# A change to a kernel

A Trainium2 kernel in raw Bass. Each change is traced through the code before it is run; then its result is given, and at the end why.

## The reference

~~~python
import numpy as np
import jax
import jax.numpy as jnp
def _softmax(x, axis=-1):
    return jax.nn.softmax(x, axis=axis)
def _gelu(x):
    return jax.nn.gelu(x, approximate=True)
def _silu(x):
    return jax.nn.silu(x)
def _sigmoid(x):
    return jax.nn.sigmoid(x)
def _layernorm(x, axis=-1, eps=1e-05):
    m = jnp.mean(x, axis=axis, keepdims=True)
    v = jnp.var(x, axis=axis, keepdims=True)
    return (x - m) / jnp.sqrt(v + eps)
def _scatter_add(tgt, idx, src, axis=0):
    return tgt.at[idx].add(src)
def _segment_sum(src, seg, n):
    return jax.ops.segment_sum(src, seg, n)
kernel_name = 'mk_gnn_ffn_d1_gnn_r16_9a5b85'
def setup_inputs(seed: int=0):
    np.random.seed(seed)
    _w = jnp.asarray
    def _rec_inputs():
        import jax
        import jax.numpy as jnp
        _gk = jax.random.key(seed)
        x = -0.0003713 + 1 * jax.random.normal(jax.random.fold_in(_gk, 1), (3125, 256), jnp.float32)
        _s = jax.random.randint(jax.random.fold_in(_gk, 2), (50000,), 0, 3125, jnp.int32)
        _d = jax.random.randint(jax.random.fold_in(_gk, 3), (50000,), 0, 3125, jnp.int32)
        _loop = jnp.arange(3125, dtype=jnp.int32)
        src = jnp.concatenate([_s, _d, _loop])
        dst = jnp.concatenate([_d, _s, _loop])
        _o = jnp.argsort(dst, stable=True)
        src = src[_o]
        dst = dst[_o]
        return (x, src, dst)
    x, src, dst = _rec_inputs()
    def _L0_gnn_setup():
        import jax, jax.numpy as jnp
        import numpy as np
        N_NODES = 3125
        N_EDGES = 50000
        D_IN = 256
        D_HID = 256
        D_OUT = 256
        GAMMA = 0.0
        K_STEPS = 6
        def _spmm(h, src, dst, inv_deg):
            msg = h[src]
            agg = jax.ops.segment_sum(msg, dst, num_segments=h.shape[0])
            return agg * inv_deg[:, None]
        def _linear_diffusion(h, src, dst, gamma=GAMMA, k=K_STEPS):
            n = h.shape[0]
            deg = jax.ops.segment_sum(jnp.ones((src.shape[0],), h.dtype), dst, num_segments=n)
            inv_deg = 1.0 / jnp.clip(deg, 1.0)
            out = h
            term = h
            for i in range(1, k + 1):
                term = (_spmm(term, src, dst, inv_deg) + gamma * term) / float(i)
                out = out + term
            return out
        key = jax.random.key(seed)
        ks = jax.random.split(key, 8)
        h = jax.random.normal(ks[0], (N_NODES, D_IN), dtype=jnp.float32)
        src = jax.random.randint(ks[1], (N_EDGES,), 0, N_NODES, dtype=jnp.int64)
        dst = jax.random.randint(ks[2], (N_EDGES,), 0, N_NODES, dtype=jnp.int64)
        s_in = 1.0 / np.sqrt(D_IN)
        s_hid = 1.0 / np.sqrt(D_HID)
        W_in = jax.random.uniform(ks[3], (D_HID, D_IN), jnp.float32, -s_in, s_in)
        b_in = jax.random.uniform(ks[4], (D_HID,), jnp.float32, -s_in, s_in)
        W_out = jax.random.uniform(ks[5], (D_OUT, D_HID), jnp.float32, -s_hid, s_hid)
        b_out = jax.random.uniform(ks[6], (D_OUT,), jnp.float32, -s_hid, s_hid)
        return {'h': h, 'src': src, 'dst': dst, 'W_in': W_in, 'b_in': b_in, 'W_out': W_out, 'b_out': b_out}
    _L0_gnn_all = _L0_gnn_setup()
    _L0_gnn_in = {k: v for k, v in _L0_gnn_all.items() if k in ('W_in', 'b_in', 'W_out', 'b_out')}
    del _L0_gnn_all
    def _L0_ffn_setup():
        import jax, jax.numpy as jnp
        import numpy as np
        E = 8
        K = 2
        D = 256
        H = 512
        DOUT = 256
        EPS = 1e-05
        key = jax.random.key(seed)
        ks = jax.random.split(key, 9)
        s = 0.02
        return {'x': jax.random.normal(ks[0], (4, 512, D), jnp.float32), 'gamma': 1.0 + 0.05 * jax.random.normal(ks[1], (D,), jnp.float32), 'beta': 0.05 * jax.random.normal(ks[2], (D,), jnp.float32), 'Wr': 0.01 * jax.random.normal(ks[3], (D, E), jnp.float32), 'br': jnp.zeros((E,), jnp.float32), 'W1': s * jax.random.normal(ks[4], (E, D, H), jnp.float32), 'b1': s * jax.random.normal(ks[5], (E, H), jnp.float32), 'W2': s * jax.random.normal(ks[6], (E, H, DOUT), jnp.float32), 'b2': s * jax.random.normal(ks[7], (E, DOUT), jnp.float32)}
    _L0_ffn_all = _L0_ffn_setup()
    _L0_ffn_in = {k: v for k, v in _L0_ffn_all.items() if k in ('gamma', 'beta', 'Wr', 'br', 'W1', 'b1', 'W2', 'b2')}
    del _L0_ffn_all
    return {'x': x, 'src': src, 'dst': dst, 'L0_gnn_W_in': _L0_gnn_in['W_in'], 'L0_gnn_b_in': _L0_gnn_in['b_in'], 'L0_gnn_W_out': _L0_gnn_in['W_out'], 'L0_gnn_b_out': _L0_gnn_in['b_out'], 'L0_ffn_gamma': _L0_ffn_in['gamma'], 'L0_ffn_beta': _L0_ffn_in['beta'], 'L0_ffn_Wr': _L0_ffn_in['Wr'], 'L0_ffn_br': _L0_ffn_in['br'], 'L0_ffn_W1': _L0_ffn_in['W1'], 'L0_ffn_b1': _L0_ffn_in['b1'], 'L0_ffn_W2': _L0_ffn_in['W2'], 'L0_ffn_b2': _L0_ffn_in['b2']}
def reference(x, src, dst, L0_gnn_W_in, L0_gnn_b_in, L0_gnn_W_out, L0_gnn_b_out, L0_ffn_gamma, L0_ffn_beta, L0_ffn_Wr, L0_ffn_br, L0_ffn_W1, L0_ffn_b1, L0_ffn_W2, L0_ffn_b2):
    import jax
    import jax.numpy as jnp
    def _L0_gnn_ref(h, src, dst, W_in, b_in, W_out, b_out):
        import jax, jax.numpy as jnp
        import numpy as np
        N_NODES = 3125
        N_EDGES = 50000
        D_IN = 256
        D_HID = 256
        D_OUT = 256
        GAMMA = 0.0
        K_STEPS = 6
        def _spmm(h, src, dst, inv_deg):
            msg = h[src]
            agg = jax.ops.segment_sum(msg, dst, num_segments=h.shape[0])
            return agg * inv_deg[:, None]
        def _linear_diffusion(h, src, dst, gamma=GAMMA, k=K_STEPS):
            n = h.shape[0]
            deg = jax.ops.segment_sum(jnp.ones((src.shape[0],), h.dtype), dst, num_segments=n)
            inv_deg = 1.0 / jnp.clip(deg, 1.0)
            out = h
            term = h
            for i in range(1, k + 1):
                term = (_spmm(term, src, dst, inv_deg) + gamma * term) / float(i)
                out = out + term
            return out
        x = h @ W_in.T + b_in
        x = jax.nn.silu(x)
        x = _linear_diffusion(x, src, dst)
        x = x @ W_out.T + b_out
        return x
    def _L0_ffn_ref(x, gamma, beta, Wr, br, W1, b1, W2, b2):
        import jax, jax.numpy as jnp
        import numpy as np
        E = 8
        K = 2
        D = 256
        H = 512
        DOUT = 256
        EPS = 1e-05
        mu = jnp.mean(x, axis=-1, keepdims=True)
        var = jnp.mean(jnp.square(x - mu), axis=-1, keepdims=True)
        xn = (x - mu) * jax.lax.rsqrt(var + EPS) * gamma + beta
        logits = jnp.einsum('bsd,de->bse', xn, Wr) + br
        top_vals, top_idx = jax.lax.top_k(logits, K)
        w = jax.nn.softmax(top_vals, axis=-1)
        w_full = jnp.einsum('bsk,bske->bse', w, jax.nn.one_hot(top_idx, E, dtype=w.dtype))
        y = jnp.zeros(x.shape[:-1] + (DOUT,), x.dtype)
        for e in range(E):
            h = jax.nn.gelu(jnp.einsum('bsd,dh->bsh', xn, W1[e]) + b1[e], approximate=False)
            y_e = jnp.einsum('bsh,hd->bsd', h, W2[e]) + b2[e]
            y = y + y_e * w_full[..., e, None]
        return y
    x = x + _L0_gnn_ref(_layernorm(x, axis=-1), src, dst, L0_gnn_W_in, L0_gnn_b_in, L0_gnn_W_out, L0_gnn_b_out)
    x = x + _L0_ffn_ref(_layernorm(x, axis=-1)[None], L0_ffn_gamma, L0_ffn_beta, L0_ffn_Wr, L0_ffn_br, L0_ffn_W1, L0_ffn_b1, L0_ffn_W2, L0_ffn_b2)[0]
    return x
_drawn_inputs = setup_inputs
def setup_inputs(seed=0):
    import zlib
    import numpy as np
    out = dict(_drawn_inputs(seed))
    spreads = {'L0_ffn_br': (0.0, 0.1)}
    factors = {'L0_ffn_gamma': 6.525, 'L0_ffn_beta': 5.26, 'L0_ffn_b1': 8.0, 'L0_ffn_b2': 4.369}
    for name, (base, spread) in spreads.items():
        noise = np.random.default_rng([zlib.crc32(name.encode()), seed]).standard_normal(out[name].shape)
        drawn = base * np.exp(spread * noise) if base else spread * noise
        out[name] = jnp.asarray(drawn.astype(out[name].dtype))
    for name, factor in factors.items():
        out[name] = (out[name] * factor).astype(out[name].dtype)
    return out
~~~

## The kernel

This version passes the check below. Parts that the changes do not touch are left out, as marked.

~~~python
from contextlib import ExitStack
import concourse.bass as bass
from concourse import mybir
F32 = mybir.dt.float32
F16 = mybir.dt.float16
I32 = mybir.dt.int32
I16 = mybir.dt.int16
ALU = mybir.AluOpType
ACT = mybir.ActivationFunctionType
AX = mybir.AxisListType
ROUND = 1.5 * 2.0**23
def gnn_ffn(nc, x, src, dst, edges, W_inT, b_in, W_outT, b_out, gamma, beta, Wr, br, W1, b1, W2, b2, out):
    N, D = x.shape
    E = src.shape[0]
    NP = 125
    T = N // NP
    DK = D // 128
    WIN = 5
# ... lines 19 to 25 left out
    STEPS = 6
# ... lines 27 to 29 left out
    NB = T // WIN
# ... lines 31 to 34 left out
    NE, _, H = W1.shape
    HK = H // 128
    TOP = 2
# ... lines 38 to 40 left out
    FT = (TOP * N + NE * 127) // 128
    TA = 15
    FA = (TOP * TA * NP - NE * 127 + 127) // 128
    FB = FT - FA
# ... lines 45 to 47 left out
    FU = 8
    FR = 4
# ... lines 50 to 52 left out
    HX = 25
    HX_EVERY = 2
    assert N % HX == 0 and T + 1 + HX * HX_EVERY <= 3 * T + 1
    assert FT % FR == 0 and FU < FA - 8
    EU = 5
# ... lines 58 to 67 stand in the diff
    h_dram = nc.dram_tensor("h_dram", (N, D), F32, kind="Internal").ap()
    hx_dram = nc.dram_tensor("hx_dram", (N, D), F32, kind="Internal").ap()
    w16_dram = nc.dram_tensor("w16_dram", (NE * 2 * 128, 2 * WP * D), F16, kind="Internal").ap()
# ... lines 71 to 76 left out
    with ExitStack() as ctx:
        def sb(name, shape, dt):
            return ctx.enter_context(nc.sbuf_tensor(name, shape, dt))
        def sem(name):
            return ctx.enter_context(nc.semaphore(name))
        ADJ = T * T * NP
        REG = 3126
        adj = sb("adj", [128, T * REG], F16)
        v_a = sb("v_a", [128, T * 2 * D], F16)
        v_b = sb("v_b", [128, T * 2 * D], F16)
        ps = ctx.enter_context(nc.psum_tensor("ps", [128, 8, 512], F32))
        def over(buf, at, n, dt, parts=128):
            size = 4 if dt in (F32, I32) else 2
            assert at % size == 0
            v = buf[0:parts, at // 2:at // 2 + n * size // 2]
            return v if dt == F16 else v.bitcast(dt)
        def of_tile(flat, i, u, at, n):
            dt, size = flat.dtype, 2 if flat.dtype == F16 else 4
            tiles = flat.bitcast(mybir.dt.uint8).rearrange("p (i u b) -> p i u b", i=T // WIN, u=WIN)
            group = bass.ds(i, 1) if not isinstance(i, int) else slice(i, i + 1)
# ... lines 97 to 109 left out
        scale = sb("scale", [128, 2], F32)
# ... lines 111 to 182 left out
        x1 = adj[0:NP, :].bitcast(F32).rearrange("p (t r) -> p t r", t=T)[:, :, 0:D]
        XW = 2 * D
# ... lines 185 to 201 left out
        def b2_part(part):
            at = XW // 2 + EW
            return ex32[:, part, at:at + D].rearrange("p a w -> p (a w)")
# ... lines 205 to 212 left out
        fa = taker(v_a)
        ident2 = fa(128, F32)
# ... lines 215 to 226 left out
        gb_max = fa(2, F32)
# ... lines 228 to 232 left out
        sh, ih, g1, g2 = (fa(NE, F32) for _ in range(4))
        b1T = fa(NE * HK, F32)
        b1_top, b1_all = fa(NE, F32), fa(NE, F32)
        tri = fa(NP, F32, NP)
# ... lines 237 to 248 stand in the diff
        xs_r = [xs_f[0:NP, j * 2 * D:(j + 1) * 2 * D] for j in range(WIN)]
        def in_part(part):
            used = [(part * REG + XW) * 2]
# ... lines 252 to 257 left out
        p4, p19, p20, p21, p22, p23 = (in_part(part) for part in (4, 19, 20, 21, 22, 23))
        GA, GB = TOP * TA // CB, TOP * T // CB
        PA, PB = 2 * FA, 2 * FB
        def by_position(take):
            return take(128 * CB, F16, NP).rearrange("p (x c) -> p x c", c=CB)
        oh_pos_a = [by_position(p4), by_position(p4), by_position(p19)]
        oh_pos_b = oh_pos_a[0:2] + [oh_pos_a[2], over(adj, (19 * REG + XW) * 2 + 256 * CB, 128 * CB, F16, NP).rearrange("p (x c) -> p x c", c=CB),
# ... lines 265 to 284 stand in the diff
        h_lo = [fc(H, F16).rearrange("h (b s) -> h b s", b=HK) for _ in range(FR)]
# ... lines 286 to 295 stand in the diff
        node = fe(N, F32, NP).rearrange("e (t p) -> e t p", t=T)
        oh_e = [fe(PARTS[0][1] * NP, F32, NP).rearrange("e (t p) -> e t p", p=NP) for _ in range(EU)]
        rows_e = [fe(D, F32, NP) for _ in range(EU)]
# ... lines 299 to 303 left out
        h_e = fe(T * D, F32, NP).rearrange("p (t f) -> p t f", t=T)
        names = """dst_in w_in_in iotas ident_ok above_ok count_sum count_row_ok count_ok start_ok deg_ok scale_ok
# ... lines 306 to 314 stand in the diff
        x_in = [sem(f"x_in{i}") for i in range(NB)]
        early_out = [sem(f"early_out{r}") for r in range(3)]
# ... lines 317 to 324 stand in the diff
        HALVES = (slice(0, 112), slice(112, NP))
        RB = [0, 1, 2, 0, 1]
        DIGITS_AT, KEYS_AT, FIRST_AT, DEGREES_AT = 3, 3, 5, 4
        ROOTS = ((0, 2 * WIN), (2 * WIN, T))
        PRIOR = [(2, 0), (2, 0), (1, 0), (2, 1), (2, 1)]
        LAST = (STEPS - 1) * T
# ... lines 331 to 333 left out
        def uses(i, u, d):
            w = (u - d) % WIN
            group = i + (u - d - w) // WIN
            return PRIOR[w][0] * group + PRIOR[w][1]
        def need(eng, s, value):
            if not (isinstance(value, int) and value <= 0):
                eng.wait_ge(s, value)
        def loaded(table, most):
            def load(j, eng):
                _, values = nc.values_load_multi_w_load_instructions(
# ... lines 344 to 357 left out
        def rows(flat, w):
            at = w if isinstance(w, int) else None
            return flat[:, slice(at, at + 1) if at is not None else bass.ds(w, 1), :].rearrange("p a f -> p (a f)")
# ... lines 361 to 417 left out
        def _(sp):
# ... lines 419 to 485 left out
            def body(i, u, has):
                m = 5 * i + u
                n = LAST + m
                if has(0):
                    if u == 0:
# ... lines 491 to 496 stand in the diff
                    e, layer = (u - 1) // 2, (u - 1) % 2
                    part = bass.ds(WIN * i - WIN + PARTS_W[e][layer], 1)
                    if u == 1:
                        sp.wait_ge(S["tile_ps"], LAST + 5 * i)
                        for k in range(2):
                            row = b2[bass.ds(2 * i - 2 + k, 1), :].broadcast_to([128, D])
                            sp.dma_start(b2_part(bass.ds(WIN * i - WIN + PARTS_W[k][0], 1)), row).then_inc(S["b2_in"], 16)
                        sp.wait_ge(S["w16_out"], 32 * 2 * NE * 2 + 32)
                    sp.dma_start(w_both(part), w16_v[bass.ds(2 * i - 2 + e, 1), layer:layer + 1, :, :, :].rearrange("a b k n w -> k (a b n w)")
                                 ).then_inc(S["w_in"], 16)
                if has(6):
# ... lines 508 to 528 stand in the diff
            g = nc.gpsimd
            g.iota(iota_g, [[1, N // WIN]], base=0, channel_multiplier=0, allow_small_or_imprecise_dtypes=True)
# ... lines 531 to 535 left out
            g.iota(iota_x, [[1, 128], [0, SL]], base=0, channel_multiplier=0,
                   allow_small_or_imprecise_dtypes=True).then_inc(S["iotas"], 1)
# ... lines 538 to 544 left out
            def sums(n, done):
                part = slice(n * N // HX, (n + 1) * N // HX)
                rows = N // HX
# ... lines 548 to 551 left out
                g.dma_start(hx_dram[part, :], bass.AP(b_out.tensor, 0, [[0, rows], [1, D]]), accum_op=ALU.add).then_inc(S["hx_ok"], 16)
# ... lines 553 to 562 left out
            with pool.If(fast == 0):
# ... lines 564 to 598 left out
                pool.wait_ge(S["hx_ok"], 96 * HX)
            pool.wait_ge(S["term_ok"], 1)
            g.memset(ident2, 0.0)
            g.memset(ident16, 0.0)
            g.memset(ones2, 1.0)
# ... lines 604 to 610 stand in the diff
            g.affine_select(out=ident16, in_=ident16, compare_op=ALU.not_equal, fill=1.0, base=0, pattern=[[-1, 128]], channel_multiplier=1)
            g.affine_select(out=tri, in_=tri, compare_op=ALU.is_gt, fill=0.0, base=0, pattern=[[1, NP]],
                            channel_multiplier=-1).then_inc(S["pool_const"], 1)
            pool.wait_ge(S["f_const"], 80)
            def body(i, u, has):
# ... lines 616 to 618 left out
                if isinstance(i, int) and m == T - 3:
                    pool.wait_ge(S["tile_ps"], LAST + T - 2)
                    g.iota(iota_xc, [[1, 128], [0, CB]], base=0, channel_multiplier=0, allow_small_or_imprecise_dtypes=True)
                    g.iota(chunk16_a.rearrange("p n c -> p (n c)"), [[T, TOP], [1, TA]], base=0, channel_multiplier=0,
                           allow_small_or_imprecise_dtypes=True)
                    g.iota(chunk16, [[CB, T * TOP // CB], [1, CB]], base=0, channel_multiplier=0,
                           allow_small_or_imprecise_dtypes=True).then_inc(S["rt_const"], 1)
                if isinstance(i, int) and m == WIN - 1:
                    pool.wait_ge(S["b1_top_ok"], 1)
                    g.partition_all_reduce(b1_all, b1_top, 128, bass.bass_isa.ReduceOp.max).then_inc(S["b1_all_ok"], 1)
            def add_beta(w, slot):
                pool.wait_ge(S["z_ok"], w + 1)
                g.tensor_tensor(xn2[slot], xn2[slot], be_bc[0:NP, :], ALU.add).then_inc(S["xn2_ok"], 1)
# ... lines 632 to 648 stand in the diff
            add_beta(T - 4, 1)
            gather(3)
# ... lines 651 to 653 left out
            add_beta(T - 2, 3)
            gather(6)
# ... lines 656 to 667 stand in the diff
            for j in range(FA - 8, FT):
                scatter(j)
# ... lines 670 to 672 left out
        def _(act):
# ... lines 674 to 682 left out
            def roots(k):
                t0, t1 = ROOTS[k]
# ... lines 685 to 759 left out
            def step(n0, s, t0, t1):
                raw, _ = w_spare(step_dest(s))
                def tiles(i, pieces):
                    for u in range(WIN):
                        high(n0, s, i, u, u)
                        if pieces and s > 2 and u < WP:
                            act.wait_ge(piece_in[u % 2], 16 * ((s - 1) * NE + (u // 2 + 1)) + 32 * i)
                            act.wait_ge(S["w16_out"], 32 * (i * WP + u + 1) + 32 * NE * 2 * (s - 3))
                            a.activation(w_hi16[:, :], raw[u % 2], ACT.Copy,
                                         scale=sw[:, bass.ds((s - 3) * NE + 2 * i + u // 2, 1)]).then_inc(S["piece_hi"], 1)
# ... lines 770 to 781 left out
            def body(i, u, has):
                m = 5 * i + u
                n = LAST + m
                if isinstance(i, int) and m == WIN:
                    act.wait_ge(S["wsc_ok"], 2)
                if u == WIN - 1 and has(1):
                    act.wait_ge(S["ve_ok"], i + 1)
                    count = WIN - 1 if isinstance(i, int) and i == 0 else WIN
                    a.activation(sd2[:, 0:count], ve2[:, 0:count], ACT.Sqrt).then_inc(S["sd_ok"], 1)
                if has(5):
                    high_rows(m - 5, u, i - 1)
                if has(0):
                    act.wait_ge(S["tile_ps"], n + 1)
                    act.wait_ge(S["h_used"], n + 2)
                    a.activation(t_hi[0:NP, :], ps[0:NP, RB[u], 0:D], ACT.Copy,
                                 scale=cinv[0:NP, STEPS - 1, bass.ds(m, 1)]).then_inc(S["hi_ok"], 1)
# ... lines 798 to 805 stand in the diff
                a.activation(xs_r[slot][:, 0:D], xn2[slot], ACT.Copy, scale=xs_scale[0:NP, 0:1]).then_inc(S["xhi_ok"], 1)
            def transposed_rows(w, k, used, bank=None):
                act.wait_ge(S["xnT_ps"], w + 1)
                need(act, S["lg_ps"], used)
                a.activation(xnT[k], ps[:, 3 + k if bank is None else bank, 0:DK * 128].rearrange("k (b p) -> k b p", b=DK)[:, :, 0:NP], ACT.Copy).then_inc(S["xnT_ok"], 1)
            def by_partition(planes, n, tiles, done):
                act.wait_ge(S["rt_by_c"], done + 1)
                by_p = planes[:, n, 0:tiles, :]
                a.activation(by_p, by_p, ACT.Copy, scale=p_plus1[0:NP, 0:1]).then_inc(S["rt_done"], 1)
            last_step(act, body)
            act.wait_ge(S["ve_ok"], NB + 1)
            a.activation(sd3, ve3, ACT.Sqrt).then_inc(S["sd_ok"], 1)
# ... lines 818 to 822 left out
            def tile(j, e):
# ... lines 824 to 829 left out
                last.then_inc(S["gelu_ok"], 1)
            def between(j):
# ... lines 832 to 839 left out
                if j == 14:
                    by_partition(planes_b, 2, FB, GA + 2)
# ... lines 842 to 850 stand in the diff
                a.activation(xT16[j % XR], ps[:, j % 2, :].bitcast(F16)[:, 0:2 * D].rearrange("k (b s) -> k b s", b=2 * DK),
                             ACT.Copy).then_inc(S["xgT_ok"], 1)
# ... lines 853 to 855 left out
            for j in range(FT):
# ... lines 857 to 860 left out
                between(j)
                if j + 1 == FA:
# ... lines 863 to 879 stand in the diff
            dve.wait_ge(S["dst_in"], 32)
            v.tensor_scalar(key_t[0:NP, :], dst_i32[:, 0:EC].rearrange("p (j g) -> p j g", g=GRAN)[:, :, 0], 1.0 / WIN, 0.5 / WIN - 0.5,
# ... lines 882 to 886 left out
            for j in range(COARSE):
                v.tensor_scalar(above[:, j, :], iota_g[0:NP, :], key[0:NP, j:j + 1], None, ALU.is_gt).then_inc(S["above_ok"], 1)
# ... lines 889 to 900 left out
            def roots(k):
                t0, t1 = ROOTS[k]
# ... lines 903 to 1036 left out
            dve.sem_inc(S["h_used"], 2)
# ... lines 1038 to 1105 left out
            with dve.If(fast == 0):
# ... lines 1107 to 1131 left out
                v.memset(adj[:, :], 0.0)
                v.memset(v_b[:, :], 0.0)
                v.memset(cinv[:, STEPS - 1, :], 0.0)
# ... lines 1135 to 1140 stand in the diff
                v.tensor_reduce(gb_max[:, 0:1], ga_bc, AX.X, ALU.max, apply_absolute_value=True)
                v.tensor_reduce(gb_max[:, 1:2], be_bc, AX.X, ALU.max, apply_absolute_value=True)
                v.drain()
# ... lines 1144 to 1194 left out
                v.tensor_reduce(per_p[:, part, :], both[:, t0:t1, :].rearrange("p t e -> p e t"), AX.X, ALU.add).then_inc(S["cnt_in"], 1)
# ... lines 1196 to 1263 left out
            def places_b():
# ... lines 1265 to 1270 left out
                    v.drain()
                first = s_top.rearrange("p (k t) -> p k t", k=TOP)[:, :, 0:TA]
                v.tensor_tensor(first, first, s_top_a[:, 0:TOP * TA].rearrange("p (k t) -> p k t", k=TOP), ALU.min)
# ... lines 1274 to 1287 stand in the diff
                v.drain()
            def one_plane(planes, n, first, count, oh, chunk):
                def along(row, width):
# ... lines 1291 to 1295 left out
                v.tensor_tensor(by_c, by_p, along(chunk, count), ALU.mult).then_inc(S["rt_by_c"], 1)
            def experts_of(count, ends, first):
# ... lines 1298 to 1307 left out
                v.tensor_scalar(empty[:, 0:count], empty[:, 0:count], ROUND, ROUND, ALU.add, ALU.subtract)
                v.drain()
# ... lines 1310 to 1362 stand in the diff
                v.bn_aggr(mv_t, stats2)
                v.drain()
            def normalise2(w, slot, r):
# ... lines 1366 to 1368 left out
                v.tensor_tensor(xn2[slot], xn2[slot], ga_bc[0:NP, :], ALU.mult).then_inc(S["z_ok"], 1)
            def low_rows(w, slot):
                dve.wait_ge(S["xhi_ok"], w + 1)
                xs = xs_r[slot]
                v.scalar_tensor_tensor(xs[:, D:2 * D], xn2[slot], xs_scale[0:NP, 0:1], xs[:, 0:D],
                                       ALU.mult, ALU.subtract).then_inc(S["xs_ok"], 1)
            def body(i, u, has):
# ... lines 1376 to 1383 left out
                if u == WIN - 1 and has(1):
                    t0, count = (0, WIN - 1) if isinstance(i, int) and i == 0 else (WIN * i - 1, WIN)
                    group = slice(t0, t0 + count) if isinstance(t0, int) else bass.ds(t0, count)
# ... lines 1387 to 1404 left out
                if has(0):
# ... lines 1406 to 1411 left out
                    else:
                        dve.wait_ge(h_in[1], 16 * (2 * ((STEPS - 1) * NB + i) + u // 2 + 1))
                    v.scalar_tensor_tensor(x1[:, bass.ds(m, 1), :].rearrange("p a f -> p (a f)"), t_hi[0:NP, :], scale[0:NP, 1:2],
                                           h_ring[0:NP, u % 2, :], ALU.mult, ALU.add).then_inc(S["h_used"], 1)
# ... lines 1416 to 1420 left out
                if isinstance(i, int) and m == T - 4:
                    second_choice(0, TA - 2)
# ... lines 1423 to 1428 stand in the diff
                    place_a()
# ... lines 1430 to 1435 stand in the diff
            v.tensor_copy(rows(mv2, last), mv_t)
            v.tensor_scalar(ve3, mv_t[:, 1:2], 1 + 1e-5, 1e-5 ** 2, ALU.mult, ALU.add)
# ... lines 1438 to 1440 left out
            dve.wait_ge(S["sd_ok"], NB + 1)
# ... lines 1442 to 1452 left out
            def between(j):
# ... lines 1454 to 1459 left out
                if j == 7:
                    v.drain()
                    first_choice(TA, T)
                if j == 8:
# ... lines 1464 to 1477 stand in the diff
                if j == 13:
                    one_plane(planes_b, 2, FA, FB, oh_pos_b[2], chunk16)
# ... lines 1480 to 1495 stand in the diff
                u, r = j % FU, j % 2
                dve.wait_ge(S["gelu_ok"], j + 1)
# ... lines 1498 to 1523 stand in the diff
            pe.wait_ge(S["iotas"], 1)
            for j in range(COARSE):
# ... lines 1526 to 1709 left out
            def between(j):
# ... lines 1711 to 1714 left out
                if j == 10:
                    pe.wait_ge(S["cnt_in"], 2)
# ... lines 1717 to 1719 left out
                    te.matmul(ps[:, 7, 308:308 + NE], ones2[0:NP, :], per_p[:, 0, :], start=False, stop=True).then_inc(S["cnt_ok"], 1)
                if j == 15:
                    positions(6, 0, planes_b, oh_pos_b, (0, 2), True, False, GA)
                if j == 16:
# ... lines 1724 to 1731 stand in the diff
            pe.wait_ge(S["w_in"], 16 * 2 * NE)
            def transposed(j):
                u, r = j % FU, j % 2
                pe.wait_ge(g_in[u], 16 * (j // FU + 1))
                if 2 <= j < 2 + LAG:
                    pe.wait_ge(S["xgT_ok"], j - 1)
                for b in range(2 * DK):
                    last = te.transpose(ps[:, r, :].bitcast(F16)[:, b * 128:(b + 1) * 128], x_g[u][:, b * 128:(b + 1) * 128], ident16)
                last.then_inc(S["xg_T"], 1)
# ... lines 1741 to 1809 left out
        args.append(nc.dram_tensor(name, a.shape, mybir.dt.from_np(a.dtype), kind="ExternalInput").ap())
# ... lines 1811 to 1816 left out
~~~

## The check

Each version is built for the chip and then run in the instruction-level simulator with its race detector on. The run must end, and the outputs must be finite and agree with the reference within bounds. A version can fail by a data race, a semaphore race, a deadlock, NaN or inf, wrong values, a read of memory that it has not written, or a refusal by the build. The simulator fills memory that was never written with NaN and refuses most reads of bytes that still belong to an earlier tile. The race detector takes semaphore waits and drains, with what follows from them, as order. Queue order serves between TensorE's matmuls and transposes, except in the row-tile case below; on another engine it does not order a compute instruction's write after an earlier compute instruction's read, whatever the distance. It also counts as data races, when nothing orders them, two engines on one PSUM bank and 32-partition quadrant, reads included; two matmuls from different row tiles of one tiling mode into one bank and quadrant; and two Pool instructions in which different Q7 cores both read or both write the same 16 partitions, the cores being counted from each operand's start partition. A wait on an engine's compute instruction covers its earlier compute instructions. Most reads of SBUF or PSUM bytes last written under another tensor's name are refused, padding included.

## Change 1, to the kernel above

~~~diff
--- before.py
+++ after.py
@@ -58,10 +58,9 @@
     PARTS = ((0, (T + 1) // 2), ((T + 1) // 2, T // 2))
     assert EC % EU == 0 and PARTS[0][1] * D <= 7 * 512
     term_dram = nc.dram_tensor("term_dram", (N, D), F32, kind="Internal").ap()
-    xs_dram = nc.dram_tensor("xs_dram", (N, 2 * D), F16, kind="Internal").ap()
-    y_dram = nc.dram_tensor("y_dram", (TOP * N + FT, D), F32, kind="Internal").ap()
+    XS = 2 * D + 16
+    xs_dram = nc.dram_tensor("xs_dram", (N, XS), F16, kind="Internal").ap()
     xs_v = xs_dram.rearrange("(t p) f -> p t f", t=T)
-    y_v = y_dram[0:TOP * N, :].rearrange("(k p t) f -> k p t f", k=TOP, t=T)
     out_v = out.rearrange("(p t) f -> p t f", t=T)
     edge_rows = edges.rearrange("(j g) k -> j (g k)", g=GRAN)
     early_dram = nc.dram_tensor("early_dram", (N, 2 * D), F16, kind="Internal").ap()
@@ -237,12 +236,13 @@
         iota_e8 = fa(NE, F32, NP)
         tile_row, spare_row = fa(FT, F32), fa(FT, F32)
         p_plus1 = fa(1, F32)
-        w_top1, w_top2 = fa(T, F32, NP), fa(T, F32, NP)
+        w_rows = fa(T * (XS - 2 * D), F16, NP).rearrange("p (t f) -> p t f", t=T)
+        w_pair = w_rows.bitcast(F32)
+        w_part, w_slot = fa(FR, F32), fa(FR, F32)
         idx_g, idx_s = fa(FT, I32), fa(FT, I32)
         exp_of, part_of = fa(FT, I32), fa(FT, I32)
-        low_scatters = fa(1, I32, 1)
         oh1, oh2, tmp1, tmp2, both, rank = (fa(T * NE, F32, NP).rearrange("p (t e) -> p t e", t=T) for _ in range(6))
-        m1, m2, n1, ex2, den, swap, w_a, w_b = (fa(T, F32, NP) for _ in range(8))
+        m1, m2, n1, ex2, den = (fa(T, F32, NP) for _ in range(5))
         xn2 = [fa(D, F32, NP) for _ in range(WIN)]
         xnT = [fa(DK * NP, F32).rearrange("k (b p) -> k b p", b=DK) for _ in range(2)]
         xs_f = fa(WIN * 2 * D, F16)
@@ -265,20 +265,19 @@
                                     by_position(p23)]
         planes_a = p19(GA * CB * PA, F16, NP).rearrange("p (n y c) -> p n y c", y=PA, c=CB)
         iota_xc = by_position(p22)
+        is_first, is_second = p22(FT, F32), p22(FT, F32)
         sum_a, sum_b = (p20(T * NE, F32, NP).rearrange("p (t e) -> p t e", t=T) for _ in range(2))
-        s_top, s_top_a, s_all, s_tile, s_pin = (p20(T * TOP, F32, NP) for _ in range(5))
+        s_top, s_top_a, s_tile, s_pin = (p20(T * TOP, F32, NP) for _ in range(4))
         pin16, tile16, chunk16 = (p20(T * TOP, F16, NP).rearrange("p (n c) -> p n c", c=CB) for _ in range(3))
         chunk16_a = p20(TA * TOP, F16, NP).rearrange("p (n c) -> p n c", c=CB)
         per_p = p20(2 * NE, F32, NP).rearrange("p (a e) -> p a e", a=2)
         totals, tiles_a, tiles_b, tiles_c, k_a, k_128, base_128 = (p20(NE, F32) for _ in range(7))
         ends_a = p20(NE + 1, F32)
-        low_top = p20(1, F32, NP)
-        low_end = p20(1, F32, 1)
-        tok_p, tok_c, tok_t, dest, empty, expert = (p21(FB, F32) for _ in range(6))
+        tok_p, tok_c, tok_t, empty, expert = (p21(FB, F32) for _ in range(5))
         le_tiles = p21(FB * NE, F32).rearrange("p (j e) -> p j e", e=NE)
         fc = taker(v_b)
         assert FU == 8
-        x_g = [over(adj, ((9 if u < 4 else 14) * REG + XW) * 2 + u % 4 * 4 * D, 2 * D, F16) for u in range(FU)]
+        x_g = [over(adj, ((9 if u < 4 else 14) * REG + XW) * 2 + u % 4 * 2 * XS, XS, F16) for u in range(FU)]
         xT16 = [fc(2 * D, F16).rearrange("k (b s) -> k b s", b=2 * DK) for _ in range(XR)]
         h_g = [fc(H, F32) for _ in range(2)]
         h_hi = [fc(H, F16).rearrange("h (b s) -> h b s", b=HK) for _ in range(FR)]
@@ -286,10 +285,7 @@
         planes_b = fc(GB * CB * PB, F16, NP).rearrange("p (n y c) -> p n y c", y=PB, c=CB)
         at_y = ((T - 1) * REG + XW) * 2
         y_sb = [over(adj, at_y + r * D * 4, D, F32) for r in range(FR)]
-        assert XW + 2 * WIN * D <= REG
-        Y_PARTS = ((19, 20, 21, 22, 23), (0, 1, 2, 3, 5))
-        y_in = [[over(adj, (Y_PARTS[k][i] * REG + XW) * 2, WIN * D, F32, NP).rearrange("p (t f) -> p t f", t=WIN) for k in range(TOP)]
-                for i in range(NB)]
+        assert XW + 4 * XS <= REG
         fe = taker(adj)
         src_e, dst_i = fe(EC, I32, NP), fe(EC, I32, NP)
         dst_e = fe(EC, F32, NP)
@@ -306,9 +302,9 @@
             early_back early_hi gathered keys_ok keyT_ps keyT_q stats_ok std_ok bound_ok ball_ok xn_ok xT_ps xT_ok h_ps
             silu_ok hw_ps hi_act h_act v_ready oh_ready win_ps win_out tile_ps hi_ok psum_read h_used f_const pool_const bo_mat
             ve_ok sd_ok z_ok xn2_ok xnT_ps xnT_ok lg_ps lg_ok xhi_ok xs_ok piece_used piece_hi w16_out
-            b2_in w_in w_top_ok w_all_ok b1_top_ok b1_all_ok wsc_ok hx_ok ex_in ex_ok cnt_in cnt_ok rt_const rt_by_c rt_done tables_ok tok_ps idx_ok low_in low_ps low_ok
+            b2_in w_in w_top_ok w_all_ok b1_top_ok b1_all_ok wsc_ok hx_ok ex_in ex_ok cnt_in cnt_ok rt_const rt_by_c rt_done tables_ok tok_ps idx_ok wts_ok w_rows_in
             pool_turn cover_sum cover_ps cover_ok term_ok e_const e_in e_col e_oh e_mm e_acc e_read e_term e_rows
-            xg_T xgT_ok ffn_h gelu_ok hs_ok ffn_y y_ok y2_ok comb_ok""".split()
+            xg_T xgT_ok ffn_h gelu_ok hs_ok ffn_y y_ok added""".split()
         S = {n: sem(n) for n in names}
         h_in = [sem(f"h_in{r}") for r in range(2)]
         h_out = [sem(f"h_out{r}") for r in range(3)]
@@ -317,8 +313,6 @@
         xs_out = [sem(f"xs_out{r}") for r in range(WIN)]
         piece_in = [sem(f"piece_in{r}") for r in range(2)]
         g_in = [sem(f"g_in{r}") for r in range(FU)]
-        y_out = [sem(f"y_out{r}") for r in range(FR)]
-        yc_in = [[sem(f"y{k}_in{i}") for i in range(NB)] for k in range(TOP)]
         out_sem = sem("out_sem")
         e_gathered = [sem(f"e_gathered{r}") for r in range(EU)]
         block = ctx.enter_context(nc.Block())
@@ -491,6 +485,8 @@
                         sp.wait_ge(S["h_used"], n + 2)
                     elif u > 1:
                         sp.wait_ge(S["h_used"], n + 1)
+                    if u == 0 and (not isinstance(i, int) or i > 0):
+                        nodes_out(i - 1)
                     sp.dma_start(h_ring[0:NP, u % 2, :],
                                  hx_v[:, bass.ds(m, 1), :].rearrange("p a f -> p (a f)")).then_inc(h_in[u % 2], 16)
                 if has_unit(i, u):
@@ -508,21 +504,22 @@
                     rows_out(m - 6, (u - 6) % WIN)
             def rows_out(w, slot):
                 sp.wait_ge(S["xs_ok"], w + 1)
-                sp.dma_start(rows(xs_v, w), xs_r[slot]).then_inc(xs_out[slot], 16)
+                sp.dma_start(rows(xs_v[:, :, 0:2 * D], w), xs_r[slot]).then_inc(xs_out[slot], 16)
+            def nodes_out(i):
+                group = slice(WIN * i, WIN * i + WIN) if isinstance(i, int) else bass.ds(WIN * i, WIN)
+                for part in HALVES:
+                    sp.dma_start(out_v[part, group, :], x1[part, group, :]).then_inc(out_sem, 16)
+            def weights_out(t0, t1, done):
+                sp.wait_ge(S["wts_ok"], done)
+                sp.dma_start(xs_v[:, t0:t1, 2 * D:XS], w_rows[:, t0:t1, :]).then_inc(S["w_rows_in"], 16)
             last_step(sp, body)
+            weights_out(0, TA, 1)
+            sp.wait_ge(S["h_used"], LAST + T + 2)
+            nodes_out(NB - 1)
             for w in range(T - 6, T):
                 rows_out(w, w % WIN)
-            sp.wait_ge(S["low_ok"], 1)
-            landed = sp.value_load(low_scatters, min_val=16, max_val=16 * (FT // FR))
-            for r in range(FR):
-                sp.wait_ge(y_out[r], landed)
-            for i in range(NB):
-                for part in HALVES:
-                    sp.dma_start(y_in[i][0][part], y_v[0, part, i * WIN:(i + 1) * WIN, :]).then_inc(yc_in[0][i], 16)
-            for i in range(NB):
-                sp.wait_ge(S["comb_ok"], i + 1)
-                for part in HALVES:
-                    sp.dma_start(out_v[part, i * WIN:(i + 1) * WIN, :], x1[part, i * WIN:(i + 1) * WIN, :]).then_inc(out_sem, 16)
+            weights_out(TA, T, 2)
+            sp.wait_ge(S["added"], 16 * FT)
             sp.wait_ge(out_sem, 32 * NB)
         @block.gpsimd
         def _(pool):
@@ -604,7 +601,7 @@
             g.memset(tri, 1.0)
             g.iota(iota_e8, [[1, NE]], base=-NE, channel_multiplier=0, allow_small_or_imprecise_dtypes=True)
             g.iota(tile_row, [[1, FT]], base=0, channel_multiplier=0, allow_small_or_imprecise_dtypes=True)
-            g.iota(spare_row, [[1, FT]], base=TOP * N, channel_multiplier=0, allow_small_or_imprecise_dtypes=True)
+            g.iota(spare_row, [[0, FT]], base=N, channel_multiplier=1, allow_small_or_imprecise_dtypes=True)
             g.iota(p_plus1, [[0, 1]], base=1, channel_multiplier=1, allow_small_or_imprecise_dtypes=True).then_inc(S["bo_mat"], 1)
             pool.wait_ge(S["bo_mat"], 1)
             g.affine_select(out=ident2, in_=ident2, compare_op=ALU.not_equal, fill=1.0, base=0, pattern=[[-1, 128]], channel_multiplier=1)
@@ -632,17 +629,21 @@
             last_step(pool, body)
             for r in range(WIN):
                 pool.wait_ge(xs_out[r], 16 * (TA // WIN))
+            pool.wait_ge(S["w_rows_in"], 16)
             pool.wait_ge(S["idx_ok"], 1)
             def gather(j):
                 u = j % FU
                 if j >= FU:
                     pool.wait_ge(S["xg_T"], j - FU + 1)
+                    pool.wait_ge(S["hs_ok"], j - FU + 1)
                 g.indirect_dma_start(x_g[u], None, xs_dram[0:TA * NP, :] if j < FA else xs_dram,
                                      bass.IndirectOffsetOnAxis(ap=idx_g[:, j:j + 1], axis=0)).then_inc(g_in[u], 16)
             def scatter(j):
                 r = j % FR
                 pool.wait_ge(S["y_ok"], j + 1)
-                g.indirect_dma_start(y_dram, bass.IndirectOffsetOnAxis(ap=idx_s[:, j:j + 1], axis=0), y_sb[r], None).then_inc(y_out[r], 16)
+                need(pool, S["added"], 16 * j)
+                g.indirect_dma_start(out, bass.IndirectOffsetOnAxis(ap=idx_s[:, j:j + 1], axis=0), y_sb[r], None,
+                                     bounds_check=N - 1, oob_is_err=False, compute_op=ALU.add).then_inc(S["added"], 16)
             for j in range(3):
                 gather(j)
             add_beta(T - 5, 0)
@@ -656,12 +657,14 @@
             add_beta(T - 1, 4)
             for j in range(7, 10):
                 gather(j)
+            pool.wait_ge(out_sem, 32 * NB)
             for j in range(FA - 8):
                 scatter(j)
                 if j + 10 < FA:
                     gather(j + 10)
             for r in range(WIN):
                 pool.wait_ge(xs_out[r], 16 * NB)
+            pool.wait_ge(S["w_rows_in"], 32)
             pool.wait_ge(S["idx_ok"], 2)
             for j in range(FA, FA + 3):
                 gather(j)
@@ -798,8 +801,13 @@
                 if has(6):
                     transposed_rows(m - 6, twin(u, 6), earlier(m, u, 6))
                 if isinstance(i, int) and m == T - 2:
+                    exponents(0, TA, 1)
                     for c in range(GA):
                         by_partition(planes_a, c, FA, c)
+                    a.activation(gb_max, gb_max, ACT.Sqrt)
+            def exponents(t0, t1, done):
+                act.wait_ge(S["ex_in"], done)
+                a.activation(ex2[:, t0:t1], m2[:, t0:t1], ACT.Exp).then_inc(S["ex_ok"], 1)
             def high_rows(w, slot, stored):
                 act.wait_ge(S["xn2_ok"], w + 1)
                 need(act, xs_out[slot], 16 * stored)
@@ -842,9 +850,8 @@
                     by_partition(planes_b, 3, FB, GA + 3)
                 if j == 15:
                     by_partition(planes_b, 4, FB, GA + 4)
-                if j == FA + 4:
-                    act.wait_ge(S["ex_in"], 1)
-                    a.activation(ex2, m2, ACT.Exp).then_inc(S["ex_ok"], 1)
+                if j == 10:
+                    exponents(TA, T, 2)
             def transposed(j):
                 act.wait_ge(S["xg_T"], j + 1)
                 need(act, S["ffn_h"], j - XR + 1)
@@ -863,17 +870,6 @@
                     act.wait_ge(S["tables_ok"], 2)
                     e_next = experts(j + 1, act)
                 e = e_next
-            for r in range(FR):
-                act.wait_ge(y_out[r], 16 * (FT // FR))
-            for i in range(NB):
-                for part in HALVES:
-                    act.dma_start(y_in[i][1][part], y_v[1, part, i * WIN:(i + 1) * WIN, :]).then_inc(yc_in[1][i], 16)
-            for i in range(NB):
-                act.wait_ge(yc_in[1][i], 32)
-                for t in range(WIN):
-                    n = i * WIN + t
-                    last = a.activation(y_in[i][1][:, t, :], y_in[i][1][:, t, :], ACT.Copy, scale=w_top2[:, n:n + 1])
-                last.then_inc(S["y2_ok"], 1)
         @block.vector
         def _(dve):
             v = nc.vector
@@ -1135,6 +1131,7 @@
                 v.drain()
             v.drain().then_inc(S["term_ok"], 1)
             def scales():
+                v.memset(w_pair, 0.0)
                 dve.wait_ge(S["f_const"], 80)
                 v.tensor_reduce(b1_top, b1T.rearrange("p (e b) -> p e b", e=NE), AX.X, ALU.max, apply_absolute_value=True)
                 v.drain().then_inc(S["b1_top_ok"], 1)
@@ -1274,14 +1271,11 @@
                 v.drain()
             def slots(top, tiles):
                 n = TOP * tiles
-                v.tensor_tensor(s_all[:, 0:tiles], top[:, 0:tiles], top[:, tiles:n], ALU.min)
-                v.tensor_tensor(s_all[:, tiles:n], top[:, 0:tiles], top[:, tiles:n], ALU.max)
-                v.drain()
-                v.tensor_scalar(s_tile[:, 0:n], s_all[:, 0:n], 1.0 / 128, 1.0 / 256 - 0.5, ALU.mult, ALU.add)
+                v.tensor_scalar(s_tile[:, 0:n], top[:, 0:n], 1.0 / 128, 1.0 / 256 - 0.5, ALU.mult, ALU.add)
                 v.drain()
                 v.tensor_scalar(s_tile[:, 0:n], s_tile[:, 0:n], ROUND, ROUND, ALU.add, ALU.subtract)
                 v.drain()
-                v.scalar_tensor_tensor(s_pin[:, 0:n], s_tile[:, 0:n], -128.0, s_all[:, 0:n], ALU.mult, ALU.add)
+                v.scalar_tensor_tensor(s_pin[:, 0:n], s_tile[:, 0:n], -128.0, top[:, 0:n], ALU.mult, ALU.add)
                 v.drain()
                 v.tensor_copy(pin16.rearrange("p n c -> p (n c)")[:, 0:n], s_pin[:, 0:n])
                 v.tensor_copy(tile16.rearrange("p n c -> p (n c)")[:, 0:n], s_tile[:, 0:n])
@@ -1310,53 +1304,33 @@
                 v.scalar_tensor_tensor(part_of[:, first:first + count], empty[:, 0:count], 3.0, expert[:, 0:count], ALU.mult, ALU.add)
                 v.drain().then_inc(S["tables_ok"], 1)
             def rows_of(table, first, count):
-                p_, c_, t_, b_, no = (r[:, 0:count] for r in (tok_p, tok_c, tok_t, dest, empty))
+                p_, c_, t_, no = (r[:, 0:count] for r in (tok_p, tok_c, tok_t, empty))
+                second = is_second[:, first:first + count]
                 v.tensor_scalar(p_, table[:, 0:count], -1.0, 0.0, ALU.add, ALU.max)
                 v.scalar_tensor_tensor(no, table[:, 0:count], 0.0, spare_row[:, first:first + count], ALU.is_equal, ALU.mult)
                 v.tensor_copy(c_, table[:, count:2 * count])
                 v.drain()
-                v.tensor_scalar(b_, c_, float(T), None, ALU.is_ge)
-                v.drain()
-                v.scalar_tensor_tensor(t_, b_, -float(T), c_, ALU.mult, ALU.add)
-                v.scalar_tensor_tensor(b_, b_, float(N), no, ALU.mult, ALU.add)
+                v.tensor_scalar(second, c_, float(T), None, ALU.is_ge)
+                v.tensor_scalar(is_first[:, first:first + count], c_, float(T), None, ALU.is_lt)
+                v.drain()
+                v.scalar_tensor_tensor(t_, second, -float(T), c_, ALU.mult, ALU.add)
                 v.drain()
                 v.scalar_tensor_tensor(idx_g[:, first:first + count], t_, float(NP), p_, ALU.mult, ALU.add)
                 v.scalar_tensor_tensor(p_, p_, float(T), t_, ALU.mult, ALU.add)
                 v.drain()
-                v.tensor_tensor(idx_s[:, first:first + count], p_, b_, ALU.add)
+                v.tensor_tensor(idx_s[:, first:first + count], p_, no, ALU.add)
                 v.drain().then_inc(S["idx_ok"], 1)
-            def low_tile():
-                v.tensor_tensor(swap, s_top[:, 0:T], s_all[:, 0:T], ALU.subtract)
-                v.tensor_reduce(low_top, s_tile[:, 0:T], AX.X, ALU.max)
-                v.drain().then_inc(S["low_in"], 1)
-                v.tensor_scalar(swap, swap, 0.0, None, ALU.is_gt)
-            def low_count():
-                dve.wait_ge(S["low_ps"], 1)
-                v.tensor_reduce(low_end, ps[0:1, 7, 320:320 + NP], AX.X, ALU.max)
-                v.drain()
-                v.tensor_scalar(low_end, low_end, 1.0 / FR, 0.5 / FR - 0.5, ALU.mult, ALU.add)
-                v.drain()
-                v.tensor_scalar(low_end, low_end, ROUND, ROUND, ALU.add, ALU.subtract)
-                v.drain()
-                v.tensor_scalar(low_scatters, low_end, 16.0, 16.0, ALU.mult, ALU.add)
-                v.drain().then_inc(S["low_ok"], 1)
-            def row_weights():
-                dve.wait_ge(S["ex_ok"], 1)
-                v.tensor_scalar(den, ex2, 1.0, None, ALU.add)
-                v.drain()
-                v.reciprocal(w_top1, den)
-                v.drain()
-                v.tensor_tensor(w_top2, ex2, w_top1, ALU.mult)
-                v.drain()
-                v.tensor_tensor(w_a, w_top1, swap, ALU.mult)
-                v.tensor_tensor(w_b, w_top2, swap, ALU.mult)
-                v.drain()
-                v.tensor_tensor(w_top1, w_top1, w_a, ALU.subtract)
-                v.tensor_tensor(w_top2, w_top2, w_b, ALU.subtract)
-                v.drain()
-                v.tensor_tensor(w_top1, w_top1, w_b, ALU.add)
-                v.tensor_tensor(w_top2, w_top2, w_a, ALU.add)
-                v.drain()
+            def margins(t0, t1):
+                v.tensor_tensor(m2[:, t0:t1], m2[:, t0:t1], m1[:, t0:t1], ALU.subtract)
+                v.drain().then_inc(S["ex_in"], 1)
+            def row_weights(t0, t1, done):
+                dve.wait_ge(S["ex_ok"], done)
+                v.tensor_scalar(den[:, t0:t1], ex2[:, t0:t1], 1.0, None, ALU.add)
+                v.drain()
+                v.reciprocal(w_pair[:, t0:t1, 0], den[:, t0:t1])
+                v.drain()
+                v.tensor_tensor(w_pair[:, t0:t1, 1], ex2[:, t0:t1], w_pair[:, t0:t1, 0], ALU.mult)
+                v.drain().then_inc(S["wts_ok"], 1)
             def statistics2(w):
                 v.bn_stats(stats2, rows(x1, w))
                 v.drain()
@@ -1423,6 +1397,7 @@
                 if isinstance(i, int) and m == T - 3:
                     first_choice(TA - 2, TA)
                     second_choice(TA - 2, TA)
+                    margins(0, TA)
                     counts(0, 0, TA)
                     prefix(0, TA)
                 if isinstance(i, int) and m == T - 2:
@@ -1430,6 +1405,7 @@
                     dve.wait_ge(S["rt_const"], 1)
                     for c in range(GA):
                         one_plane(planes_a, c, 0, FA, oh_pos_a[c], chunk16_a)
+                    row_weights(0, TA, 1)
             last_step(dve, body)
             last = T - 1
             statistics2(last)
@@ -1464,14 +1440,14 @@
                     second_choice(TA, T)
                     counts(1, TA, T)
                 if j == 9:
-                    v.tensor_tensor(m2, m2, m1, ALU.subtract)
-                    v.drain().then_inc(S["ex_in"], 1)
+                    margins(TA, T)
                     prefix(TA, T)
                 if j == 10:
                     ends_b.append(place_b())
                     places_b()
                 if j == 11:
                     slots(s_top, T)
+                    row_weights(TA, T, 2)
                 if j == 12:
                     one_plane(planes_b, 0, FA, FB, oh_pos_b[0], chunk16)
                     one_plane(planes_b, 1, FA, FB, oh_pos_b[1], chunk16)
@@ -1480,16 +1456,11 @@
                     one_plane(planes_b, 3, FA, FB, oh_pos_b[3], chunk16)
                 if j == 14:
                     one_plane(planes_b, 4, FA, FB, oh_pos_b[4], chunk16)
-                    low_tile()
                 if j == 15:
                     experts_of(FB, ends_b[0], FA)
                 if j == 16:
                     dve.wait_ge(S["tok_ps"], 2)
                     rows_of(ps[:, 6, 0:PB], FA, FB)
-                if j == 18:
-                    low_count()
-                if j == FA + 8:
-                    row_weights()
             def transposed(j):
                 pass
             def hidden(j, b, e, part):
@@ -1498,26 +1469,24 @@
                 need(dve, S["ffn_y"], j - FR + 1)
                 hh, hl = h_hi[u % FR].rearrange("h b s -> h (b s)"), h_lo[u % FR].rearrange("h b s -> h (b s)")
                 v.tensor_scalar(hh, h_g[r], sh[:, bass.ds(e, 1)], None, ALU.mult)
-                v.drain()
+                weights = x_g[u].bitcast(F32)[:, D:D + 2]
+                v.tensor_scalar(w_part[:, j % FR:j % FR + 1], weights[:, 0:1], is_first[:, j:j + 1], None, ALU.mult)
+                v.drain()
+                v.scalar_tensor_tensor(w_slot[:, j % FR:j % FR + 1], weights[:, 1:2], is_second[:, j:j + 1], w_part[:, j % FR:j % FR + 1],
+                                       ALU.mult, ALU.add)
                 v.scalar_tensor_tensor(hl, h_g[r], sh[:, bass.ds(e, 1)], hh, ALU.mult, ALU.subtract).then_inc(S["hs_ok"], 1)
             def result(j, b, e, part, alone):
                 u, r = j % FU, j % 2
                 dve.wait_ge(S["ffn_y"], j + 1)
-                need(dve, y_out[j % FR], 16 * (j // FR))
-                v.scalar_tensor_tensor(y_sb[u % FR], ps[:, 4 + r, 0:D], g2[:, bass.ds(e, 1)], b2_part(bass.ds(part, 1)),
-                                       ALU.mult, ALU.add).then_inc(S["y_ok"], 1)
+                need(dve, S["added"], 16 * (j - FR + 1))
+                y = y_sb[u % FR]
+                v.scalar_tensor_tensor(y, ps[:, 4 + r, 0:D], g2[:, bass.ds(e, 1)], b2_part(bass.ds(part, 1)),
+                                       ALU.mult, ALU.add)
+                v.drain()
+                v.tensor_scalar(y, y, w_slot[:, j % FR:j % FR + 1], None, ALU.mult).then_inc(S["y_ok"], 1)
             def tables_ready():
                 pass
             ffn_tiles(dve, FT, FA, LAG, (experts, parts), 1, transposed, hidden, result, between, tables_ready)
-            for i in range(NB):
-                dve.wait_ge(yc_in[0][i], 32)
-                for t in range(WIN):
-                    n = i * WIN + t
-                    v.scalar_tensor_tensor(x1[:, n, :], y_in[i][0][:, t, :], w_top1[:, n:n + 1], x1[:, n, :], ALU.mult, ALU.add)
-                dve.wait_ge(S["y2_ok"], i + 1)
-                v.drain()
-                group = x1[:, i * WIN:(i + 1) * WIN, :]
-                v.tensor_tensor(group, group, y_in[i][1], ALU.add).then_inc(S["comb_ok"], 1)
         @block.tensor
         def _(pe):
             te = nc.tensor
@@ -1724,8 +1693,6 @@
                     positions(6, 0, planes_b, oh_pos_b, (2, 4), False, False, GA)
                 if j == 17:
                     positions(6, 0, planes_b, oh_pos_b, (4, 5), False, True, GA).then_inc(S["tok_ps"], 1)
-                    pe.wait_ge(S["low_in"], 1)
-                    te.transpose(ps[0:1, 7, 320:320 + NP], low_top, ident2[0:NP, 0:NP]).then_inc(S["low_ps"], 1)
             def tables_ready():
                 pe.wait_ge(S["tables_ok"], 2)
             pe.wait_ge(S["tables_ok"], 1)
~~~

### Trace

1. The hunks in order:
- xs_dram rows widen to XS = 528 fp16; y_dram goes.
- w_rows/w_pair, w_part and w_slot enter v_a; w_top1/2, swap, w_a, w_b and low_scatters leave.
- is_first/is_second enter part 22 of adj; s_all, low_top, low_end and dest leave.
- x_g slots grow to XS; y_in goes.
- Semaphores wts_ok, w_rows_in and added replace low_*, y2_ok, comb_ok, y_out and yc_in.
- SP stores x1 into `out` during the last step and stores the weights beside the rows.
- Pool: spare_row becomes N + partition; gathers also wait hs_ok; scatters accumulate into `out`.
- ACT: exponents in two parts, a Sqrt on gb_max, combine removed.
- DVE: memset of w_pair, unsorted slots, rows_of with choice flags, margins/row_weights in two parts, weight applied in result, combine removed.
- PE: the low_top transpose goes.

2. Constants: T=25, NP=125, N=3125, FT=7266//128=56, FA=2861//128=22, FB=34. GB indexes five planes, so CB=10 and GA=3. A row is 528 fp16 = 1056 bytes; four x_g slots take 4224 bytes. XW + 4·XS = 512+2112 = 2624 ≤ 3126, so the assert holds. Each slot starts on a multiple of 4, and `[:, D:D + 2]` in fp32 is fp16 512..515, the first two weights of the row.

3. Space. Part 22 holds iota_xc, 128·10·2 = 2560 bytes, plus 448 new bytes, in at most 5228. In v_a the new names take 800+32 bytes and the removed ones 200+4+300, a growth of 328 of 25600. Several takers are left out, so no total can be formed.

4. Who writes the row tail? `v.memset(w_pair, 0.0)` clears all 8 fp32 of each of 25 rows on 125 partitions; row_weights writes columns 0 and 1. The SP DMA follows `wts_ok`, incremented on a drain. All 16 fp16 columns are therefore defined before a gather. Is v_a free at the memset? It follows `v.drain().then_inc(S["term_ok"], 1)` in the code, and Pool writes ident2 and tile_row in v_a on that same signal, so DVE already holds the order.

5. w_rows_in: could the second DMA's increments meet Pool's wait for 16? The Trainium skill's DMA page warns that two DMAs in flight on one semaphore can do that. The second store waits `wts_ok` 2, from DVE between(11), which follows tiles that need gather(0), issued after Pool's wait. The second DMA cannot start before that wait has passed. At 32 both have landed.

6. DRAM ranges: rows_out writes columns 0:512, weights_out 512:528. Phase A gathers read `xs_dram[0:TA * NP]`, rows below 1875; weights_out(TA,T) writes rows from 1875. No overlap is left. Phase B waits xs_out 80 and w_rows_in 32.

7. nodes_out(i-1) at u=0: the preceding wait is h_used ≥ n+2 with n = LAST+5i, and h_used starts at 2. For i=1, LAST+5 increments include x1 rows 0..4. For i=4, rows through 19 are complete. The last group waits LAST+T+2. DMAs number 5·2, giving 160 = 32·NB. x1 has no later writer, since the combine is gone. Group 0 is static and excluded by `i > 0`.

8. Accumulation: Pool waits out_sem 160 before scatter(0), so the base is in HBM. scatter(j) waits added 16j, so only one accumulate is ever in flight. Within a DMA, do destinations repeat? A tile serves one expert and a token's two choices name different experts, so real rows are unique. Empty slots have p=0, t=0 and index 3125+partition, above bounds_check 3124, and are skipped. Real slots give p·25+t, matching out_v.

9. Weight choice: slots no longer sorts, so chunk value k·25+t carries the choice itself. For chunk 0..24 is_first is 1 and w = 1/(1+e); for 25..49 is_second is 1 and w = e/(1+e). Multiplying after `g2*ps + b2` equals the reference's weighted y_e. Empty slots gather row 0, finite, and are discarded.

10. hidden/result on DVE: w_part, drain, w_slot, then result has a drain before reading w_slot. hidden(4) rewrites slot 0 behind its own drain, after result(0). y_sb reuse: result(4) waits 16, so scatter(0) has landed; result(55) waits 16·52, scatter(51). x_g reads are ordered after g_in through PE, ACT and gelu_ok, and Pool's new hs_ok wait orders the overwrite; hs_ok sits on the instruction after both weight operations.

11. Does the hs_ok wait close a cycle? gather(8) needs hidden(0); tiles 0..7 are already issued. gather(j+10) needs hidden(j+2), with tiles through j+9 issued and result(j+2) needing scatter(j-2). At j=11, gather(21) needs hidden(13), and result(13) needs scatter(9). gather(24) needs hidden(16), with tiles through 23 issued and scatters through 13. It hangs only if PE transposes lead hidden by about eight tiles; v_b leaves space for about six xT16 buffers. LAG itself is left out; nothing printed shows such a lead.

12. Exponents: margins at T-3 increments ex_in 1, ACT at T-2 answers with ex_ok 1, then row_weights at T-2. ACT issues it before by_partition, and its own preceding waits concern tiles up to T-2. Second part: DVE 9, ACT 10, DVE 11, ascending. SP's wts_ok wait after last_step needs no store still pending: high_rows(19) needs 48 on xs_out[4], and rows 4, 9 and 14 are stored in the body.

13. margins directly follows second_choice and rewrites m2. Whether second_choice ends in a drain stands in left-out lines; counts followed it at once before, and it reads the masks built last, which suggests a drain. gb_max under Sqrt is non-negative, and ex_in orders ACT after the scales reads.

14. Forecast: no fault is found on the printed lines. The riskiest new access is the accumulating scatter into `out`, closed by the wait for out_sem 160 and by `need(pool, S["added"], 16 * j)`. What remains uncertain is the v_a total, the end of second_choice and LAG. A pass is expected.

Verdict before the run: it passes the check (chance of passing: 77 in 100).

### Result

The version produced NaN or inf.

~~~text
NonfiniteError: v_a has 129 nan elements, 0.43%
~~~

## Trying a fix

The message counts 129 NaN among the elements of one read of `v_a`; 0.43% makes that about 30000. `weights_out(0, TA, 1)` reads `w_rows[:, 0:15, :]`, 125·15·16 = 30000 fp16. Only two of a row's eight fp32 words hold weights, 3750 words in all. A finite fp32 viewed as two fp16 can show NaN in its low half, whose five exponent bits are all ones about once in 32: some 117. So the weights are likely sound and the F16 view is the fault, set off by storing fp32 bits through `w_rows`. The gather, with the same view of `xs_dram`, would meet it next. A repair must move rows as F32: a pair of finite fp16 never shows an fp32 exponent of all ones, since its high half would need exponent 31. Both stores and the gather therefore change together.

~~~diff
--- before.py
+++ after.py
@@ -60,5 +60,5 @@
     term_dram = nc.dram_tensor("term_dram", (N, D), F32, kind="Internal").ap()
     XS = 2 * D + 16
-    xs_dram = nc.dram_tensor("xs_dram", (N, XS), F16, kind="Internal").ap()
+    xs_dram = nc.dram_tensor("xs_dram", (N, XS // 2), F32, kind="Internal").ap()
     xs_v = xs_dram.rearrange("(t p) f -> p t f", t=T)
     out_v = out.rearrange("(p t) f -> p t f", t=T)
@@ -505,5 +505,5 @@
             def rows_out(w, slot):
                 sp.wait_ge(S["xs_ok"], w + 1)
-                sp.dma_start(rows(xs_v[:, :, 0:2 * D], w), xs_r[slot]).then_inc(xs_out[slot], 16)
+                sp.dma_start(rows(xs_v[:, :, 0:D], w), xs_r[slot].bitcast(F32)).then_inc(xs_out[slot], 16)
             def nodes_out(i):
                 group = slice(WIN * i, WIN * i + WIN) if isinstance(i, int) else bass.ds(WIN * i, WIN)
@@ -512,5 +512,5 @@
             def weights_out(t0, t1, done):
                 sp.wait_ge(S["wts_ok"], done)
-                sp.dma_start(xs_v[:, t0:t1, 2 * D:XS], w_rows[:, t0:t1, :]).then_inc(S["w_rows_in"], 16)
+                sp.dma_start(xs_v[:, t0:t1, D:XS // 2], w_pair[:, t0:t1, :]).then_inc(S["w_rows_in"], 16)
             last_step(sp, body)
             weights_out(0, TA, 1)
@@ -637,5 +637,5 @@
                     pool.wait_ge(S["xg_T"], j - FU + 1)
                     pool.wait_ge(S["hs_ok"], j - FU + 1)
-                g.indirect_dma_start(x_g[u], None, xs_dram[0:TA * NP, :] if j < FA else xs_dram,
+                g.indirect_dma_start(x_g[u].bitcast(F32), None, xs_dram[0:TA * NP, :] if j < FA else xs_dram,
                                      bass.IndirectOffsetOnAxis(ap=idx_g[:, j:j + 1], axis=0)).then_inc(g_in[u], 16)
             def scatter(j):
~~~

Every transfer of the widened row now sees 264 fp32: 256 pairs of finite fp16 and eight finite words, so no view shows NaN. Row bytes, offsets, space and semaphores stay the same, and PE still reads its 512 fp16 columns. The new risk is a bitcast of a slice, a form the kernel already uses. Larger is a fault hidden behind the first message: the accumulating scatter, its bounds check and the later waits have not been shown to run. Chance of passing: 77 in 100.

The patched version passed the check.

The run bears out the dtype reading and shows no second fault; it was not run on a chip. The patch moves the same bytes with the same waits, so it only quiets the check, and gives up nothing. "A repair must move rows as F32" is too strong: an integer type would carry the same bits. "no view shows NaN" is false: columns 512 to 515 of `x_g` still can as F16, though no printed line reads them so. Only the gather moves 264 fp32 of a row; `rows_out` moves 256 and `weights_out` the other eight. No hunk was tested alone.

## Why change 1 failed

The deciding rule is that this checker judges a DMA operand by the dtype of the view through which it is read; the count and the passing run together show it. The Trainium skill's DMA page calls an ordinary copy a memcpy and ties casting to differing dtypes. Both sides were F16 here and the transposes take columns 0 to 511, so only the checker objects. Before the change the weights stayed in F32 views, were moved by no printed DMA, and `xs_dram` held genuine fp16 values.

The trace in hindsight. Step 4 stopped short. Its "All 16 fp16 columns are therefore defined before a gather" holds in that every byte is written, but written bytes need not be finite values of the type that carries them. Step 9's "Empty slots gather row 0, finite" holds for the weights only as F32; as F16, the type of that gather, their low halves can be NaN. Step 14 went wrong: it found no fault, named the scatter as the riskiest new access and expected a pass. The printed lines showed the gap: `w_rows = fa(T * (XS - 2 * D), F16, NP)`, `w_pair = w_rows.bitcast(F32)`, and a store that names `w_rows`, not `w_pair`. Testing the fp16 exponent field of the weights' lower halves would have predicted roughly a hundred NaNs on any schedule. Step 2 noted the fp32 view of the fp16 row, but never asked under which dtype the row travelled.

The run of the patched version showed no second fault. That version leaves the semaphores, the waits and the accumulating scatter of the change as they were.

To carry over. When a change packs fp32 values into an fp16-typed row and moves them by DMA, check the dtype of every DMA operand that carries them: under this checker, arbitrary fp32 low halves read as fp16 give NaNs at about one in 32, even though the copy is bytewise.
